# A change to a kernel

A Trainium2 kernel in raw Bass for eight cores. Each change is traced through the code before it is run; then its result is given, and at the end why.

## The reference

~~~python
import numpy as np
import jax
import jax.numpy as jnp
def _softmax(x, axis=-1):
    return jax.nn.softmax(x, axis=axis)
def _gelu(x):
    return jax.nn.gelu(x, approximate=True)
def _silu(x):
    return jax.nn.silu(x)
def _sigmoid(x):
    return jax.nn.sigmoid(x)
def _layernorm(x, axis=-1, eps=1e-5):
    m = jnp.mean(x, axis=axis, keepdims=True)
    v = jnp.var(x, axis=axis, keepdims=True)
    return (x - m) / jnp.sqrt(v + eps)
def _scatter_add(tgt, idx, src, axis=0):
    return tgt.at[idx].add(src)
def _segment_sum(src, seg, n):
    return jax.ops.segment_sum(src, seg, n)
kernel_name = 'mk_seq_preln_d1_jaxref_1024_a85ac7'
def setup_inputs(seed: int = 0):
    np.random.seed(seed)
    _w = jnp.asarray
    def _L0_attn_setup():
        import jax, jax.numpy as jnp
        import numpy as np
        N_HEAD = 16
        key = jax.random.key(seed)
        ks = jax.random.split(key, 5)
        B, T, C = (4, 1024, 1024)
        d = C // N_HEAD
        x = jax.random.normal(ks[0], (B, T, C), dtype=jnp.float32)
        w_attn = jax.random.normal(ks[1], (C, 3 * C), dtype=jnp.float32) * 0.02
        w_proj = jax.random.normal(ks[2], (C, C), dtype=jnp.float32) * 0.02
        embk = 0.02 * jax.random.normal(ks[3], (T, d), dtype=jnp.float32)
        embv = 0.02 * jax.random.normal(ks[4], (T, d), dtype=jnp.float32)
        return {'x': x, 'w_attn': w_attn, 'w_proj': w_proj, 'embk': embk, 'embv': embv}
    _L0_attn_in = _L0_attn_setup()
    def _L0_ffn_setup():
        import jax, jax.numpy as jnp
        import numpy as np
        B, S, D, H, E = (4, 2048, 1024, 2048, 8)
        key = jax.random.key(seed)
        ks = jax.random.split(key, 8)
        scale = 0.02
        return {'x': jax.random.normal(ks[0], (B, S, D), dtype=jnp.float32), 'Wr': jax.random.normal(ks[1], (D, E), dtype=jnp.float32) * scale, 'br': jnp.zeros((E,), dtype=jnp.float32), 'W1': jax.random.normal(ks[2], (E, D, H), dtype=jnp.float32) * scale, 'b1': jnp.zeros((E, H), dtype=jnp.float32), 'W2': jax.random.normal(ks[3], (E, H, D), dtype=jnp.float32) * scale, 'b2': jnp.zeros((E, D), dtype=jnp.float32)}
    _L0_ffn_in = _L0_ffn_setup()
    _d = {
        "L0_attn_x": _L0_attn_in["x"],
        "L0_attn_w_attn": _L0_attn_in["w_attn"],
        "L0_attn_w_proj": _L0_attn_in["w_proj"],
        "L0_attn_embk": _L0_attn_in["embk"],
        "L0_attn_embv": _L0_attn_in["embv"],
        "L0_ffn_Wr": _L0_ffn_in["Wr"],
        "L0_ffn_br": _L0_ffn_in["br"],
        "L0_ffn_W1": _L0_ffn_in["W1"],
        "L0_ffn_b1": _L0_ffn_in["b1"],
        "L0_ffn_W2": _L0_ffn_in["W2"],
        "L0_ffn_b2": _L0_ffn_in["b2"],
    }
    _x0 = _d["L0_attn_x"]
    _d["L0_attn_x"] = jax.random.normal(jax.random.fold_in(jax.random.key(seed), 1), (8, 2048, 1024), dtype=_x0.dtype)
    del _x0
    return _d
def reference(L0_attn_x, L0_attn_w_attn, L0_attn_w_proj, L0_attn_embk, L0_attn_embv, L0_ffn_Wr, L0_ffn_br, L0_ffn_W1, L0_ffn_b1, L0_ffn_W2, L0_ffn_b2):
    def _L0_attn_ref(x, w_attn, w_proj, embk, embv):
        import jax, jax.numpy as jnp
        import numpy as np
        N_HEAD = 16
        B, T, C = x.shape
        H = N_HEAD
        d = C // H
        qkv = x @ w_attn
        q, k, v = jnp.split(qkv, 3, axis=2)
        q = q.reshape(B, T, H, d).transpose(0, 2, 1, 3)
        k = k.reshape(B, T, H, d).transpose(0, 2, 1, 3)
        v = v.reshape(B, T, H, d).transpose(0, 2, 1, 3)
        idx = jnp.arange(T)
        rel = jnp.tril(idx[:, None] - idx[None, :])
        rk = embk[rel]
        rv = embv[rel]
        scale = 1.0 / np.sqrt(d).astype(np.float32)
        att = jnp.einsum('bhtd,bhsd->bhts', q, k) * scale + jnp.einsum('bhtd,tsd->bhts', q, rk)
        causal = idx[None, :] <= idx[:, None]
        att = jnp.where(causal[None, None], att, -jnp.inf)
        att = jax.nn.softmax(att, axis=-1)
        y = jnp.einsum('bhts,bhsd->bhtd', att, v) + jnp.einsum('bhts,tsd->bhtd', att, rv)
        y = y.transpose(0, 2, 1, 3).reshape(B, T, C)
        return y @ w_proj
    def _L0_ffn_ref(x, Wr, br, W1, b1, W2, b2):
        import jax, jax.numpy as jnp
        import numpy as np
        B, S, D, H, E = (4, 2048, 1024, 2048, 8)
        d = x.shape[-1]
        tokens = x.reshape(-1, d)
        logits = tokens @ Wr + br
        probs = jax.nn.softmax(logits, axis=-1)
        expert = jnp.argmax(probs, axis=-1)
        max_prob = jnp.take_along_axis(probs, expert[:, None], axis=-1)
        h = jax.nn.relu(jnp.einsum('td,edh->teh', tokens, W1) + b1[None])
        y = jnp.einsum('teh,ehd->ted', h, W2) + b2[None]
        out = jnp.take_along_axis(y, expert[:, None, None], axis=1)[:, 0, :]
        return (out * max_prob).reshape(x.shape)
    x = L0_attn_x
    x = x + _L0_attn_ref(_layernorm(x, axis=-1), L0_attn_w_attn, L0_attn_w_proj, L0_attn_embk, L0_attn_embv)
    x = x + _L0_ffn_ref(_layernorm(x, axis=-1), L0_ffn_Wr, L0_ffn_br, L0_ffn_W1, L0_ffn_b1, L0_ffn_W2, L0_ffn_b2)
    return x
~~~

## The kernel

This version passes the check below. Parts that the changes do not touch are left out, as marked.

~~~python
import numpy as np
import ml_dtypes
import concourse.bass as bass
import concourse.mybir as mybir
from concourse.bass_utils import run_bass_kernel_spmd
from concourse.bass import AP
from contextlib import ExitStack
F32 = mybir.dt.float32
U32 = mybir.dt.uint32
I32 = mybir.dt.int32
BF16 = mybir.dt.bfloat16
AF = mybir.ActivationFunctionType
ALU = mybir.AluOpType
AXX = mybir.AxisListType.X
T = 2048
C = 1024
NT = 16
HD = 2048
NE = 8
NEGBIG = -1.0e30
NV = 256
# ... lines 22 to 24 left out
WR = 1280
PAD = 384
# ... lines 27 to 38 stand in the diff
        self.uses = [0] * size
        self.n = 0
# ... lines 41 to 111 left out
def build():
    nc = bass.Bass("TRN2", target_bir_lowering=False)
    x_in = nc.dram_tensor("x", [T, C], F32, kind="ExternalInput").ap()
    w_attn = nc.dram_tensor("w_attn", [C, 3 * C], F32, kind="ExternalInput").ap()
# ... lines 116 to 126 stand in the diff
    pcol_in = nc.dram_tensor("pcol", [128, 2], F32, kind="ExternalInput").ap()
# ... lines 128 to 138 stand in the diff
    stage1 = projection_order()
    stage2 = attention_order()
# ... lines 141 to 143 left out
    grp_no = {}
    for kind, a, b in stage1 + stage2:
        if kind in ("k", "qk"):
            banks.take((kind, a, b))
        elif kind in ("q", "v", "r"):
# ... lines 149 to 154 left out
        elif kind in ("yt", "xt"):
# ... lines 156 to 163 left out
    with ExitStack() as gctx:
        E = gctx.enter_context
        def sem(name):
            return E(nc.semaphore(name))
        eye_sb = E(nc.sbuf_tensor("eye_sb", [128, 128], BF16))
        upper_sb = E(nc.sbuf_tensor("upper_sb", [128, 128], BF16))
        onesm_sb = E(nc.sbuf_tensor("onesm_sb", [128, 128], BF16))
        crow_sb = E(nc.sbuf_tensor("crow_sb", [128, NCROW], F32))
# ... lines 172 to 174 left out
        wr_sb = E(nc.sbuf_tensor("wr_sb", [128, 64], BF16))
        ekr_sb = E(nc.sbuf_tensor("ekr_sb", [128, ND], BF16))
        evf_sb = E(nc.sbuf_tensor("evf_sb", [128, 64], F32))
        st_sb = E(nc.sbuf_tensor("st_sb", [128, 64], F32))
        cst_sb = E(nc.sbuf_tensor("cst_sb", [128, 8], F32))
# ... lines 180 to 184 left out
        s_const = sem("s_const")
        s_ms = sem("s_ms")
# ... lines 187 to 189 left out
        s_xsz = sem("s_xsz")
# ... lines 191 to 202 left out
        s_exp = sem("s_exp")
        s_pw = [sem(f"s_pw{k}") for k in range(4)]
        s_bt = [sem(f"s_bt{k}") for k in range(3)]
        s_av = sem("s_av")
        s_yr = sem("s_yr")
# ... lines 208 to 215 left out
        s_bld = sem("s_bld")
        s_rt = sem("s_rt")
# ... lines 218 to 234 stand in the diff
        with ExitStack() as actx:
            A = actx.enter_context
            q_sb = A(nc.sbuf_tensor("q_sb", [128, NT * XW], BF16))
# ... lines 238 to 244 stand in the diff
                B = p1.enter_context
                xnT = B(nc.sbuf_tensor("xnT", [128, 2 * 8 * 512], BF16))
                wqkv_sb = B(nc.sbuf_tensor("wqkv_sb", [128, 8 * 3072], BF16))
# ... lines 248 to 255 stand in the diff
            bt_sb = A(nc.sbuf_tensor("bt_sb", [128, 6 * ND], BF16))
            s_sb = A(nc.sbuf_tensor("s_sb", [128, 2 * T], F32))
            wproj_sb = A(nc.sbuf_tensor("wproj_sb", [128, 8 * C], BF16))
            y_sb = A(nc.sbuf_tensor("y_sb", [128, C], BF16))
            yT_sb = A(nc.sbuf_tensor("yT_sb", [128, C], BF16))
            ps_s = [A(nc.psum_tensor(f"ps_s{k}", [128, 512], F32)) for k in range(4)]
            ps_t = [A(nc.psum_tensor(f"ps_t{k}", [128, 1024], BF16)) for k in range(2)]
# ... lines 263 to 277 stand in the diff
            r16_sb = A(nc.sbuf_tensor("r16_sb", [128, 5 * 16], F32))
            r8_sb = A(nc.sbuf_tensor("r8_sb", [128, 4 * 8], F32))
            cmp_sb = A(nc.sbuf_tensor("cmp_sb", [128, 8 * 23], F32))
            eb_sb = A(nc.sbuf_tensor("eb_sb", [128, 3 * NB], F32))
            pos_sb = A(nc.sbuf_tensor("pos_sb", [128, NT], U32))
# ... lines 283 to 289 stand in the diff
        def xt(i):
            return xt_sb[:, (i % 2) * C:(i % 2 + 1) * C]
# ... lines 292 to 295 left out
        def xn2(i):
            return q_sb[:, i * XW:i * XW + C]
# ... lines 298 to 321 left out
        def key_chunks(v):
            return chunks((v // 16 + 1) * 128)
        def count(u, ring, by=16):
            return by * (u // ring + 1)
        def w1(q, k0, k1):
            return w_sb[:, q * 32768 + k0 * HD:q * 32768 + k1 * HD]
# ... lines 328 to 338 stand in the diff
            return AP(t16.tensor, t16.offset, [t16.ap[0], [1, NT], [0, 8]])
# ... lines 340 to 353 stand in the diff
        def bank_ready(eng, key):
            k, use = bank_of[key]
            eng.wait_ge(s_full[k], use + 1)
            return k
        def tbank_ready(eng, key):
            k, use = tbanks.at[key]
            eng.wait_ge(s_tfull[k], use + 1)
            return k
        def first_stage_over(eng):
# ... lines 363 to 369 stand in the diff
                if t >= 2:
                    sp.wait_ge(s_xn, t - 1)
                sp.dma_start(out=xt(t), in_=x_in[t * 128:(t + 1) * 128, :]).then_inc(s_x[t % 2], 16)
# ... lines 373 to 375 left out
                sp.dma_start(out=rs[n * 128:(n + 1) * 128, 0:128], in_=zero_sb[:, 0:128]).then_inc(s_neg, 16)
            for n in range(NSLOT * 2):
# ... lines 378 to 384 stand in the diff
                if kind in ("rw", "rd", "pw", "bt"):
# ... lines 386 to 417 left out
                elif kind == "bt":
# ... lines 419 to 421 left out
                    for hh in range(2):
                        row = ((u % NSLOT) * 2 + hh) * 128
# ... lines 424 to 426 left out
                elif kind == "xl":
# ... lines 428 to 430 left out
                    sp.dma_start(out=xt(i), in_=x_in[i * 128:(i + 1) * 128, :]).then_inc(s_xq[i % 2], 16)
                elif kind == "xst":
# ... lines 433 to 458 stand in the diff
                o = (n % 2) * 32
                act.wait_ge(s_st, 3 * (n + 1))
                act.activation(st_sb[:, o + 16:o + 17], st_sb[:, o + 14:o + 15], AF.Ln, bias=cst_sb[:, 0:1]).then_inc(s_rs, 1)
# ... lines 462 to 485 left out
            for kind, u, b in stage2:
# ... lines 487 to 515 left out
                elif kind == "xt":
                    k = tbank_ready(act, ("xt", u))
                    bank_ready(act, ("proj", u, 1))
                    act.copy(yT_sb[:], ps_t[k][:]).then_inc(s_tfree[k], 1)
# ... lines 520 to 532 stand in the diff
            w = min(8, v // 16 + 1 - 8 * g) * 128
            k = tbank_ready(eng, ("t", key))
# ... lines 535 to 537 left out
        def vector_prog(dve):
            dve.memset(cst_sb[:, 0:1], 1e-5).then_inc(s_ms, 1)
            dve.memset(cst_sb[:, 1:2], -0.5).then_inc(s_ms, 1)
            dve.memset(cst_sb[:, 2:3], 0.0).then_inc(s_ms, 1)
            dve.memset(cst_sb[:, 3:4], 0.125).then_inc(s_ms, 1)
# ... lines 543 to 548 stand in the diff
            dve.wait_ge(s_fill, 1)
            dve.memset(fill_sb[:, C + 2:C + 4].bitcast(U32), OUT).then_inc(s_fill, 1)
# ... lines 551 to 585 left out
            for kind, u, b in stage2:
                if kind == "qk":
# ... lines 588 to 599 left out
                    if e <= lo:
                        zero = rel(u, -1, 0)
                        bias = AP(zero.tensor, zero.offset, [zero.ap[0], [0, e - a]])
                    else:
                        bias = rel(u, a - lo, e - lo)
# ... lines 605 to 631 left out
                    norm_stats(NT + u, x)
# ... lines 633 to 640 stand in the diff
                    dve.tensor_tensor(lg_sb[:, u * 8:(u + 1) * 8], ps_s[k][:, 0:8], br_sb[:], ALU.add).then_inc(s_free[k], 1)
# ... lines 642 to 658 left out
            dve.tensor_copy(AP(q_f, 512, [[NT * XW // 2, 128], [XW // 2, NT]]), gate16).then_inc(s_rt, 1)
            dve.tensor_copy(AP(q_i, 513, [[NT * XW // 2, 128], [XW // 2, NT]]), tokid_sb[:]).then_inc(s_rt, 1)
# ... lines 661 to 671 stand in the diff
            c8 = cmp_sb[:, 0:64].rearrange("p (e f) -> p e f", f=8)
            dve.tensor_tensor(c8, AP(nb8.tensor, nb8.offset, [nb8.ap[0], [0, 8], [1, 8]]),
                              low88.rearrange("p (e f) -> p e f", f=8), ALU.mult).then_inc(s_rt, 1)
            dve.wait_ge(s_rt, 15)
            dve.tensor_reduce(end8, c8, axis=AXX, op=ALU.add).then_inc(s_rt, 1)
# ... lines 677 to 683 stand in the diff
            dve.tensor_tensor(lg_sb[:], lg_sb[:], oh_sb[:], ALU.mult).then_inc(s_rt, 1)
            dve.wait_ge(s_rt, 20)
            dve.tensor_reduce(pos16, per_tile(lg_sb[:]), axis=AXX, op=ALU.add).then_inc(s_rt, 1)
# ... lines 687 to 698 left out
            dve.tensor_scalar(wf, same, float(OUT), pcol_sb[:, 0:1], ALU.mult, ALU.add).then_inc(s_rt, 1)
            dve.wait_ge(s_rt, 28)
            dve.scalar_tensor_tensor(widx_sb[:], eb, 128.0, wf, ALU.mult, ALU.add).then_inc(s_rt, 1)
# ... lines 702 to 727 stand in the diff
                if use > 0:
# ... lines 729 to 735 left out
            def transposes(key, src, n):
                k = tbank_free(key)
                for cb in range(n):
                    ins = pe.transpose(ps_t[k][:, cb * 128:(cb + 1) * 128], src[:, cb * 128:(cb + 1) * 128], eye_sb[:])
                ins.then_inc(s_tfull[k], 1)
            pe.wait_ge(s_const, NCONST)
            for kind, g, p in stage1:
# ... lines 743 to 753 left out
                for kk in range(8):
                    xcol = (g % 2) * 4096 + kk * 512
                    if kind == "v":
                        ins = pe.matmul(ps_s[k][:], xnT[:, xcol + (p // 2) * 128:xcol + (p // 2 + 1) * 128],
                                        wqkv_sb[:, kk * 3072 + 2 * C + (p % 2) * 512:kk * 3072 + 2 * C + (p % 2 + 1) * 512],
                                        start=(kk == 0), stop=(kk == 7))
                    else:
                        wcol = kk * 3072 + (C if kind == "k" else 0) + p * 128
                        ins = pe.matmul(ps_s[k][:], wqkv_sb[:, wcol:wcol + 128], xnT[:, xcol:xcol + 512],
# ... lines 763 to 768 left out
            for kind, u, b in stage2:
# ... lines 770 to 810 left out
                elif kind == "proj":
# ... lines 812 to 815 left out
                    for dc in range(2):
                        k = bank_free(("proj", u, dc))
                        for kk in range(8):
                            ins = pe.matmul(ps_s[k][:], yT_sb[:, kk * 128:(kk + 1) * 128],
# ... lines 820 to 825 left out
                elif kind == "lg":
# ... lines 827 to 829 left out
                    for kk in range(8):
                        ins = pe.matmul(ps_s[k][:, 0:8], yT_sb[:, kk * 128:(kk + 1) * 128], wr_sb[:, kk * 8:(kk + 1) * 8],
# ... lines 832 to 835 left out
            for d in range(1, 17):
                ins = pe.matmul(ps_rank[:, d * 8:136], onesm_sb[:], oh_sb[:, 0:(17 - d) * 8],
                                start=False, stop=(d == 16), skip_group_check=True)
            ins.then_inc(s_rank, 1)
            def onehot(n):
                b = steps[n]
                return ohx_sb[:, b * 128:(b + 1) * 128]
# ... lines 843 to 860 stand in the diff
                pe.wait_ge(s_free[k], banks.uses[k])
                pe.wait_ge(s_free[2 + k], rbanks.uses[k])
# ... lines 863 to 890 stand in the diff
            gp.dma_start(out=ekr32[0:64, :], in_=ekr_in).then_inc(s_const, 16)
            gp.dma_start(out=ekr32[64:128, :], in_=ekr_in).then_inc(s_const, 16)
            for j in range(3):
# ... lines 894 to 896 left out
                if j == 0:
                    gp.dma_start(out=evr32.rearrange("p (n d) -> p n d", d=64),
                                 in_=evr_in.rearrange("(n p) d -> p n d", p=128)).then_inc(s_const, 16)
                    gp.dma_start(out=evf_sb[:], in_=AP(evr_in.tensor, 0, [[0, 128], [1, 64]])).then_inc(s_const, 16)
                    gp.dma_start(out=upper_sb[:], in_=upper_in).then_inc(s_const, 16)
                    gp.dma_start(out=crow_sb[:], in_=AP(crow_in.tensor, 0, [[0, 128], [1, NCROW]])).then_inc(s_const, 16)
# ... lines 903 to 912 stand in the diff
            gp.tensor_copy(btab_sb[0:8, :], bt32_sb[0:8, :]).then_inc(s_btab, 1)
            gp.tensor_copy(btab_sb[32:40, :], bt32_sb[32:40, :]).then_inc(s_btab, 1)
            gp.wait_ge(s_btab, 3)
            gp.tensor_tensor(bt32_sb[32:40, :], bt32_sb[32:40, :], btab_sb[32:40, :], ALU.subtract).then_inc(s_btab, 1)
            gp.wait_ge(s_btab, 4)
# ... lines 918 to 941 stand in the diff
                                      q_sb[:, i * XW:(i + 1) * XW].bitcast(I32), None,
# ... lines 943 to 980 stand in the diff
        with nc.Block() as block:
# ... lines 982 to 987 left out
    return nc
# ... lines 989 to 995 stand in the diff
    pcol[32:40, 1] = np.arange(8)
# ... lines 997 to 1002 stand in the diff
        _BUILD_CACHE["nc"] = build()
    return _BUILD_CACHE["nc"]
def kernel(L0_attn_x, L0_attn_w_attn, L0_attn_w_proj, L0_attn_embk, L0_attn_embv,
           L0_ffn_Wr, L0_ffn_br, L0_ffn_W1, L0_ffn_b1, L0_ffn_W2, L0_ffn_b2):
    x = np.ascontiguousarray(np.asarray(L0_attn_x, dtype=np.float32))
    w_attn = np.ascontiguousarray(np.asarray(L0_attn_w_attn, dtype=np.float32))
# ... lines 1009 to 1019 stand in the diff
    evr = np.ascontiguousarray(embv[far_first])
    nc = _get_nc()
    common = dict(w_attn=w_attn, w_proj=w_proj, ekr=ekr, evr=evr,
                  wr=wr, br=br, w1=w1, b1=b1, w2=w2, b2=b2,
# ... lines 1024 to 1027 left out
~~~

## The check

Each version is built for the chip and then run in the instruction-level simulator with its race detector on. The run must end, and the outputs must be finite and agree with the reference within bounds. A version can fail by a data race, a semaphore race, a deadlock, NaN or inf, wrong values, a read of memory that it has not written, or a refusal by the build. The simulator fills memory that was never written with NaN and refuses most reads of bytes that still belong to an earlier tile.

## Change 1, to the kernel above

~~~diff
--- before.py
+++ after.py
@@ -27,12 +27,13 @@
 NSLOT = 8
 R_AHEAD = 10
 Y_LAG = 8
-NB = 23
-NA = 12
+NB = 15
+NA = 8
 XW = 1040
 OUT = 1 << 20
-NCONST = 15 * 16
-NCROW = 8 + 15 + 64 + NB
+NCONST = 13 * 16
+NCROW = 8 + 7 + 64 + NB
+WP = 4
 class Ring:
     def __init__(self, size):
         self.at = {}
@@ -116,11 +117,11 @@
     w_proj = nc.dram_tensor("w_proj", [C, C], F32, kind="ExternalInput").ap()
     ekr_in = nc.dram_tensor("ekr", [64, ND], F32, kind="ExternalInput").ap()
     evr_in = nc.dram_tensor("evr", [ND, 64], F32, kind="ExternalInput").ap()
-    wr_in = nc.dram_tensor("wr", [C, NE], F32, kind="ExternalInput").ap()
+    wr_in = nc.dram_tensor("wr", [128, 64], F32, kind="ExternalInput").ap()
     br_in = nc.dram_tensor("br", [1, NE], F32, kind="ExternalInput").ap()
-    w1_in = nc.dram_tensor("w1", [NE, C, HD], F32, kind="ExternalInput").ap()
-    b1_in = nc.dram_tensor("b1", [NE, HD], F32, kind="ExternalInput").ap()
-    w2_in = nc.dram_tensor("w2", [NE, HD, C], F32, kind="ExternalInput").ap()
+    w1_in = nc.dram_tensor("w1", [NE * 128, 8 * HD], F32, kind="ExternalInput").ap()
+    b1_in = nc.dram_tensor("b1", [NE * 128, 16], F32, kind="ExternalInput").ap()
+    w2_in = nc.dram_tensor("w2", [NE * 128, 16 * C], F32, kind="ExternalInput").ap()
     b2_in = nc.dram_tensor("b2", [NE, C], F32, kind="ExternalInput").ap()
     eye_bf = nc.dram_tensor("eye_bf", [128, 128], BF16, kind="ExternalInput").ap()
     crow_in = nc.dram_tensor("crow", [1, NCROW], F32, kind="ExternalInput").ap()
@@ -128,11 +129,9 @@
     tokid_in = nc.dram_tensor("tokid", [128, NT], I32, kind="ExternalInput").ap()
     upper_in = nc.dram_tensor("upper", [128, 128], BF16, kind="ExternalInput").ap()
     y_out = nc.dram_tensor("y", [T, C], F32, kind="ExternalOutput").ap()
-    w1b = nc.dram_tensor("w1b", [NE * 128, 8 * HD], BF16, kind="Internal").ap()
-    w2b = nc.dram_tensor("w2b", [NE * 128, 16 * C], BF16, kind="Internal").ap()
-    xs_w = nc.dram_tensor("xs", [NB * 128, XW // 2], I32, kind="Internal").ap()
+    xs_w = nc.dram_tensor("xs", [NB * 256, XW // 2], I32, kind="Internal").ap()
     xs = xs_w.bitcast(BF16)
-    btab = nc.dram_tensor("btab", [40, HD + C], BF16, kind="Internal").ap()
+    btab = nc.dram_tensor("btab", [40, C], BF16, kind="Internal").ap()
     x_spill = nc.dram_tensor("x_spill", [T, C], F32, kind="Internal").ap()
     rs = nc.dram_tensor("rs", [NSLOT * 2 * 128, WR], BF16, kind="Internal").ap()
     bm = nc.dram_tensor("bm", [NSLOT * 2 * 128, WR], BF16, kind="Internal").ap()
@@ -218,17 +217,15 @@
         s_rexp = sem("s_rexp")
         s_rank = sem("s_rank")
         s_scat = sem("s_scat")
-        s_wb = sem("s_wb")
         s_wf = [sem(f"s_wf{k}") for k in range(2)]
         s_w1 = [sem(f"s_w1{k}") for k in range(2)]
         s_w2 = [sem(f"s_w2{k}") for k in range(2)]
+        s_b1 = [sem(f"s_b1{k}") for k in range(2)]
         s_xb = [sem(f"s_xb{k}") for k in range(3)]
         s_meta = [sem(f"s_meta{k}") for k in range(4)]
         s_xg = [sem(f"s_xg{k}") for k in range(3)]
         s_h = sem("s_h")
         s_relu = sem("s_relu")
-        s_t = sem("s_t")
-        s_hT = sem("s_hT")
         s_o = sem("s_o")
         s_ev = sem("s_ev")
         s_y = [sem(f"s_y{k}") for k in range(3)]
@@ -238,7 +235,7 @@
             pt_sb = A(nc.sbuf_tensor("pt_sb", [128, 3 * 1024], BF16))
             neg_sb = A(nc.sbuf_tensor("neg_sb", [128, 128], BF16))
             evr_sb = A(nc.sbuf_tensor("evr_sb", [128, 8 * 64], BF16))
-            A(nc.sbuf_tensor("gap_sb", [128, 128], BF16))
+            gap_sb = A(nc.sbuf_tensor("gap_sb", [128, 128], BF16))
             k_sb = A(nc.sbuf_tensor("k_sb", [128, 8 * T], BF16))
             v_sb = A(nc.sbuf_tensor("v_sb", [128, 16 * C], BF16))
             with ExitStack() as p1:
@@ -248,8 +245,8 @@
                 xn_sb = B(nc.sbuf_tensor("xn_sb", [128, 2 * C], BF16))
                 zero_sb = B(nc.sbuf_tensor("zero_sb", [128, WR // 2], BF16))
                 fill_sb = B(nc.sbuf_tensor("fill_sb", [128, XW], BF16))
-                btab_sb = B(nc.sbuf_tensor("btab_sb", [40, HD + C], BF16))
-                bt32_sb = B(nc.sbuf_tensor("bt32_sb", [40, HD + C], F32))
+                btab_sb = B(nc.sbuf_tensor("btab_sb", [40, C], BF16))
+                bt32_sb = B(nc.sbuf_tensor("bt32_sb", [40, C], F32))
             rel_sb = A(nc.sbuf_tensor("rel_sb", [128, 6 * (PAD + NK)], BF16))
             prv_sb = A(nc.sbuf_tensor("prv_sb", [128, 4 * ND], BF16))
             p_sb = A(nc.sbuf_tensor("p_sb", [128, 2 * 2 * T], BF16))
@@ -263,15 +260,14 @@
             ps_y = [A(nc.psum_tensor(f"ps_y{k}", [128, 512], F32)) for k in range(2)]
         with ExitStack() as fctx:
             A = fctx.enter_context
-            h_sb = A(nc.sbuf_tensor("h_sb", [128, 2 * HD], BF16))
-            hT_sb = A(nc.sbuf_tensor("hT_sb", [128, 2 * HD], BF16))
-            xg_sb = A(nc.sbuf_tensor("xg_sb", [128, 3 * C], F32))
-            o_sb = A(nc.sbuf_tensor("o_sb", [128, 3 * C], F32))
+            hT_sb = A(nc.sbuf_tensor("hT_sb", [128, 2 * 4096], BF16))
+            xg_sb = A(nc.sbuf_tensor("xg_sb", [128, 3 * 2 * C], F32))
             w_sb = A(nc.sbuf_tensor("w_sb", [128, 2 * 32768], BF16))
             ohx_sb = A(nc.sbuf_tensor("ohx_sb", [40, NB * 128], BF16))
-            bias_sb = A(nc.sbuf_tensor("bias_sb", [40, HD + C], BF16))
-            xb_sb = A(nc.sbuf_tensor("xb_sb", [128, 3 * C], BF16))
-            meta_sb = A(nc.sbuf_tensor("meta_sb", [128, 4 * 2], I32))
+            bias_sb = A(nc.sbuf_tensor("bias_sb", [40, C], BF16))
+            b1_sb = A(nc.sbuf_tensor("b1_sb", [128, 2 * 16], F32))
+            xb_sb = A(nc.sbuf_tensor("xb_sb", [128, 3 * 2 * C], BF16))
+            meta_sb = A(nc.sbuf_tensor("meta_sb", [128, 4 * 4], I32))
             d_sb = A(nc.sbuf_tensor("d_sb", [128, 128], F32))
             pr_sb = A(nc.sbuf_tensor("pr_sb", [128, 128], F32))
             oh_sb = A(nc.sbuf_tensor("oh_sb", [128, 128], BF16))
@@ -283,7 +279,7 @@
             widx_sb = A(nc.sbuf_tensor("widx_sb", [128, NB], U32))
         steps = [(n % 2) * NA + n // 2 for n in range(NB)]
         last_group = max(grp_no, key=grp_no.get)
-        N_MS = 9
+        N_MS = 10
         N_NEG = NSLOT * 2 * 16
         q_f = q_sb[:].bitcast(F32).tensor
         q_i = q_sb[:].bitcast(I32).tensor
@@ -328,11 +324,18 @@
         def w2(q, m0, m1):
             return w_sb[:, q * 32768 + 16384 + m0 * C:q * 32768 + 16384 + m1 * C]
         def xb(n):
-            return xb_sb[:, (n % 3) * C:(n % 3 + 1) * C]
-        def meta_gate(n):
-            return meta_sb[:, (n % 4) * 2:(n % 4) * 2 + 1].bitcast(F32)
-        def meta_token(n):
-            return meta_sb[:, (n % 4) * 2 + 1:(n % 4) * 2 + 2].bitcast(U32)
+            return xb_sb[:, (n % 3) * 2 * C:(n % 3 + 1) * 2 * C]
+        def hT(n, m):
+            return hT_sb[:, (n % 2) * 4096 + m * 256:(n % 2) * 4096 + (m + 1) * 256]
+        def xg(n, half):
+            o = (n % 3 * 2 + half) * C
+            return xg_sb[:, o:o + C]
+        def meta_gate(n, half):
+            o = (n % 4 * 2 + half) * 2
+            return meta_sb[:, o:o + 1].bitcast(F32)
+        def meta_token(n, half):
+            o = (n % 4 * 2 + half) * 2
+            return meta_sb[:, o + 1:o + 2].bitcast(U32)
         def per_tile(t):
             return t.rearrange("p (i e) -> p i e", e=8)
         def spread_e(t16):
@@ -340,14 +343,14 @@
         def spread_i(t8):
             return AP(t8.tensor, t8.offset, [t8.ap[0], [0, NT], [1, 8]])
         iota8 = crow_sb[:, 0:8]
-        thr15 = crow_sb[:, 8:23]
-        low88 = crow_sb[:, 23:87]
-        bidx = crow_sb[:, 87:87 + NB]
+        thr7 = crow_sb[:, 8:15]
+        low88 = crow_sb[:, 15:79]
+        bidx = crow_sb[:, 79:79 + NB]
         mx16, sum16, gate16, v16, pos16 = [r16_sb[:, k * 16:(k + 1) * 16] for k in range(5)]
         nb8, end8, s8, n8 = [r8_sb[:, k * 8:(k + 1) * 8] for k in range(4)]
         eb, same, wf = [eb_sb[:, k * NB:(k + 1) * NB] for k in range(3)]
-        ps_lg = ps_y[0]
         ps_rank = ps_y[1]
+        ps_o = [ps_t[0][:].bitcast(F32), ps_t[1][:].bitcast(F32), ps_y[0][:], ps_y[1][:]]
         def bank_done(eng, key):
             k, use = bank_of[key]
             eng.wait_ge(s_free[k], use + 1)
@@ -363,7 +366,7 @@
             bank_ready(eng, ("v", 3, 7))
             eng.wait_ge(s_neg, 2 * N_NEG)
             eng.wait_ge(s_zero, N_NEG)
-            eng.wait_ge(s_xsz, 16 * NB)
+            eng.wait_ge(s_xsz, 16 * 2 * NB)
             eng.wait_ge(s_bst, 16)
         def sync_prog(sp):
             for t in range(NT):
@@ -378,7 +381,7 @@
                 sp.dma_start(out=bm[n * 128:(n + 1) * 128, :].rearrange("p (n c) -> p n c", n=2),
                              in_=AP(zero_sb[:].tensor, 0, [[WR // 2, 128], [0, 2], [1, WR // 2]])).then_inc(s_zero, 16)
             sp.wait_ge(s_fill, 2)
-            for b in range(NB):
+            for b in range(2 * NB):
                 sp.dma_start(out=xs_w[b * 128:(b + 1) * 128, :], in_=fill_sb[:].bitcast(I32)).then_inc(s_xsz, 16)
             for kind, u, b in stage2:
                 i = u // 8 if kind in ("rw", "rd", "pw", "bt") else u
@@ -433,26 +436,25 @@
                     bank_done(sp, ("proj", i, 0))
                     bank_done(sp, ("proj", i, 1))
                     sp.dma_start(out=x_spill[i * 128:(i + 1) * 128, :], in_=xt(i)).then_inc(s_spill[i % 2], 16)
-                elif kind == "av" and u == last_group:
-                    sp.wait_ge(s_wb, 16 * 128)
-                    sp.wait_ge(s_av, len(grp_no))
-                    sp.dma_start(out=w1(0, 0, 8), in_=w1b[0:128, :]).then_inc(s_wf[0], 16)
-                    sp.dma_start(out=w2(0, 0, 16), in_=w2b[0:128, :]).then_inc(s_wf[1], 16)
             sp.wait_ge(s_rt, 1)
             sp.wait_ge(s_bst, 16)
             sp.dma_start(out=bias_sb[:], in_=btab).then_inc(s_bld, 16)
             sp.wait_ge(s_scat, 16 * NT)
             for n, b in enumerate(steps):
                 if n >= 4:
-                    sp.wait_ge(s_y[(n - 4) % 3], 16 * ((n - 4) // 3 + 1))
-                sp.dma_start(out=meta_sb[:, (n % 4) * 2:(n % 4 + 1) * 2],
-                             in_=xs_w[b * 128:(b + 1) * 128, C // 2:C // 2 + 2]).then_inc(s_meta[n % 4], 16)
+                    sp.wait_ge(s_y[(n - 4) % 3], 32 * ((n - 4) // 3 + 1))
+                for half in range(2):
+                    row = b * 256 + half * 128
+                    sp.dma_start(out=meta_sb[:, (n % 4 * 2 + half) * 2:(n % 4 * 2 + half) * 2 + 2],
+                                 in_=xs_w[row:row + 128, C // 2:C // 2 + 2]).then_inc(s_meta[n % 4], 16)
                 if n >= 3:
-                    sp.wait_ge(s_h, 4 * (n - 2))
-                sp.dma_start(out=xb(n).rearrange("p (k t) -> p k t", k=8), in_=xs[b * 128:(b + 1) * 128, 0:C],
-                             transpose=True).then_inc(s_xb[n % 3], 16)
+                    sp.wait_ge(s_h, 16 * (n - 2))
+                for half in range(2):
+                    row = b * 256 + half * 128
+                    sp.dma_start(out=xb(n).rearrange("p (k t) -> p k t", k=8)[:, :, half * 128:(half + 1) * 128],
+                                 in_=xs[row:row + 128, 0:C], transpose=True).then_inc(s_xb[n % 3], 16)
             for k in range(3):
-                sp.wait_ge(s_y[k], 16 * ((NB - k + 2) // 3))
+                sp.wait_ge(s_y[k], 32 * ((NB - k + 2) // 3))
         def scalar_prog(act):
             act.wait_ge(s_ms, N_MS)
             def norm_scale(n):
@@ -520,13 +522,15 @@
             act.wait_ge(s_rt, 3)
             act.activation(pr_sb[:], d_sb[:], AF.Exp, bias=cst_sb[:, 2:3]).then_inc(s_rexp, 1)
             for n in range(NB):
-                for c in range(4):
-                    act.wait_ge(s_h, 4 * n + c + 1)
-                    if n >= 2:
-                        act.wait_ge(s_t, 2 * (n - 1))
-                    act.activation(AP(h_sb[:].tensor, (n % 2) * HD + c * 32, [[2 * HD, 128], [128, 16], [1, 32]]),
-                                   ps_s[c][:].rearrange("p (a m) -> p m a", m=16), AF.Relu,
-                                   bias=cst_sb[:, 2:3]).then_inc(s_relu, 1)
+                q = n % 2
+                act.wait_ge(s_b1[q], 16 * (n // 2 + 1))
+                for m in range(16):
+                    if m % 2 == 0:
+                        act.wait_ge(s_h, 16 * n + m + 2)
+                    if n >= 2 and m == 0:
+                        act.wait_ge(s_o, 4 * (n - 1))
+                    act.activation(hT(n, m), ps_s[m // 2 % 4][:, m % 2 * 256:m % 2 * 256 + 256], AF.Relu,
+                                   bias=b1_sb[:, q * 16 + m:q * 16 + m + 1]).then_inc(s_relu, 1)
         def copy_group(eng, copy, key):
             n = grp_no[key]
             v, g = key
@@ -543,6 +547,7 @@
             dve.memset(onesm_sb[:], 1.0).then_inc(s_ms, 1)
             dve.memset(zero_sb[:], 0.0).then_inc(s_ms, 1)
             dve.memset(neg_sb[:], NEGBIG).then_inc(s_ms, 1)
+            dve.memset(gap_sb[:], 0.0).then_inc(s_ms, 1)
             dve.memset(AP(q_sb[:].tensor, C + 4, [[NT * XW, 128], [XW, NT], [1, XW - C - 4]]), 0.0).then_inc(s_ms, 1)
             dve.memset(sum_sb[:], 0.0).then_inc(s_ms, 1)
             dve.memset(fill_sb[:], 0.0).then_inc(s_fill, 1)
@@ -633,8 +638,7 @@
                 elif kind == "norm":
                     o = (u % 2) * 32
                     dve.wait_ge(s_rs, 2 * (NT + u) + 2)
-                    dve.tensor_scalar(xn2(u).rearrange("p (k a) -> p k a", k=8), xt(u).rearrange("p (a k) -> p k a", k=8),
-                                      st_sb[:, o + 13:o + 14], st_sb[:, o + 15:o + 16],
+                    dve.tensor_scalar(xn2(u), xt(u), st_sb[:, o + 13:o + 14], st_sb[:, o + 15:o + 16],
                                       ALU.subtract, ALU.mult).then_inc(s_xn2, 1)
                 elif kind == "lg":
                     k = bank_ready(dve, ("lg", u))
@@ -661,11 +665,11 @@
             dve.wait_ge(s_rank, 1)
             dve.tensor_copy(n8, ps_rank[:, 128:136]).then_inc(s_rt, 1)
             dve.wait_ge(s_rt, 11)
-            c15 = cmp_sb[:, 0:120].rearrange("p (e k) -> p e k", k=15)
-            dve.tensor_tensor(c15, AP(n8.tensor, n8.offset, [n8.ap[0], [1, 8], [0, 15]]),
-                              AP(thr15.tensor, thr15.offset, [thr15.ap[0], [0, 8], [1, 15]]), ALU.is_gt).then_inc(s_rt, 1)
+            c7 = cmp_sb[:, 0:56].rearrange("p (e k) -> p e k", k=7)
+            dve.tensor_tensor(c7, AP(n8.tensor, n8.offset, [n8.ap[0], [1, 8], [0, 7]]),
+                              AP(thr7.tensor, thr7.offset, [thr7.ap[0], [0, 8], [1, 7]]), ALU.is_gt).then_inc(s_rt, 1)
             dve.wait_ge(s_rt, 12)
-            dve.tensor_reduce(nb8, c15, axis=AXX, op=ALU.add).then_inc(s_rt, 1)
+            dve.tensor_reduce(nb8, c7, axis=AXX, op=ALU.add).then_inc(s_rt, 1)
             dve.wait_ge(s_rt, 13)
             dve.tensor_scalar(nb8, nb8, 1.0, None, ALU.add).then_inc(s_rt, 1)
             dve.wait_ge(s_rt, 14)
@@ -677,7 +681,7 @@
             dve.wait_ge(s_rt, 16)
             dve.tensor_tensor(s8, end8, nb8, ALU.subtract).then_inc(s_rt, 1)
             dve.wait_ge(s_rt, 17)
-            dve.tensor_scalar(s8, s8, 128.0, None, ALU.mult).then_inc(s_rt, 1)
+            dve.tensor_scalar(s8, s8, 256.0, None, ALU.mult).then_inc(s_rt, 1)
             dve.wait_ge(s_rt, 18)
             dve.tensor_tensor(per_tile(lg_sb[:]), per_tile(ps_rank[:, 0:128]), spread_i(s8), ALU.add).then_inc(s_rt, 1)
             dve.wait_ge(s_rt, 19)
@@ -702,26 +706,14 @@
             dve.tensor_scalar(ohx_sb[:].rearrange("p (b t) -> p b t", t=128),
                               AP(eb.tensor, eb.offset, [[3 * NB, 40], [1, NB], [0, 128]]),
                               pcol_sb[0:40, 1:2], None, ALU.is_equal).then_inc(s_rt, 1)
-            def out_rows(n):
-                for dc in range(2):
-                    dve.wait_ge(s_o, 2 * n + dc + 1)
-                    if dc == 0:
-                        dve.wait_ge(s_xg[n % 3], 16 * (n // 3 + 1))
-                        if n >= 3:
-                            dve.wait_ge(s_y[n % 3], 16 * (n // 3))
-                    cols = slice((n % 3) * C + dc * 512, (n % 3) * C + (dc + 1) * 512)
-                    dve.scalar_tensor_tensor(o_sb[:, cols], ps_y[dc][:], meta_gate(n), xg_sb[:, cols],
-                                             ALU.mult, ALU.add).then_inc(s_ev, 1)
             for n in range(NB):
-                if n >= 1:
-                    out_rows(n - 1)
-                for hf in range(2):
-                    dve.wait_ge(s_t, 2 * n + hf + 1)
-                    if n >= 2:
-                        dve.wait_ge(s_o, 2 * (n - 1))
-                    dve.tensor_copy(hT_sb[:, (n % 2) * HD + hf * 1024:(n % 2) * HD + (hf + 1) * 1024],
-                                    ps_t[hf][:]).then_inc(s_hT, 1)
-            out_rows(NB - 1)
+                dve.wait_ge(s_xg[n % 3], 32 * (n // 3 + 1))
+                for half in range(2):
+                    for dc in range(2):
+                        dve.wait_ge(s_o, 4 * n + 2 * half + dc + 1)
+                        o = xg(n, half)[:, dc * 512:(dc + 1) * 512]
+                        dve.scalar_tensor_tensor(o, ps_o[2 * half + dc], meta_gate(n, half), o,
+                                                 ALU.mult, ALU.add).then_inc(s_ev, 1)
         def tensor_prog(pe):
             def bank_free(key):
                 k, use = bank_of[key]
@@ -843,18 +835,19 @@
             def second(n):
                 q = n % 2
                 if n == 0:
-                    pe.wait_ge(s_wf[1], 16)
+                    pe.wait_ge(s_wf[1], 16 * WP)
                 else:
-                    pe.wait_ge(s_w2[q], 16 * ((n + 1) // 2))
-                pe.wait_ge(s_hT, 2 * n + 2)
-                for dc in range(2):
-                    if n >= 1:
-                        pe.wait_ge(s_ev, 2 * (n - 1) + dc + 1)
-                    for m in range(16):
-                        pe.matmul(ps_y[dc][:], hT_sb[:, (n % 2) * HD + m * 128:(n % 2) * HD + (m + 1) * 128],
-                                  w2(q, m, m + 1)[:, dc * 512:(dc + 1) * 512], start=(m == 0), stop=False)
-                    pe.matmul(ps_y[dc][:], onehot(n), bias_sb[:, HD + dc * 512:HD + (dc + 1) * 512],
-                              start=False, stop=True).then_inc(s_o, 1)
+                    pe.wait_ge(s_w2[q], 16 * WP * ((n + 1) // 2))
+                pe.wait_ge(s_relu, 16 * n + 16)
+                for half in range(2):
+                    for dc in range(2):
+                        if n >= 1:
+                            pe.wait_ge(s_ev, 4 * (n - 1) + 2 * half + dc + 1)
+                        for m in range(16):
+                            pe.matmul(ps_o[2 * half + dc], hT(n, m)[:, half * 128:(half + 1) * 128],
+                                      w2(q, m, m + 1)[:, dc * 512:(dc + 1) * 512], start=(m == 0), stop=False)
+                        pe.matmul(ps_o[2 * half + dc], onehot(n), bias_sb[:, dc * 512:(dc + 1) * 512],
+                                  start=False, stop=True).then_inc(s_o, 1)
             pe.wait_ge(s_rt, 30)
             pe.wait_ge(s_bld, 16)
             for k in range(2):
@@ -863,28 +856,20 @@
             for n in range(NB):
                 q = n % 2
                 if n == 0:
-                    pe.wait_ge(s_wf[0], 16)
+                    pe.wait_ge(s_wf[0], 16 * WP)
                 else:
-                    pe.wait_ge(s_w1[q], 16 * ((n + 1) // 2))
-                pe.wait_ge(s_xb[n % 3], 16 * (n // 3 + 1))
-                for c in range(4):
-                    if n >= 1:
-                        pe.wait_ge(s_relu, 4 * (n - 1) + c + 1)
+                    pe.wait_ge(s_w1[q], 16 * WP * ((n + 1) // 2))
+                pe.wait_ge(s_xb[n % 3], 32 * (n // 3 + 1))
+                for m in range(16):
+                    if m % 2 == 0 and 16 * n + m >= 8:
+                        pe.wait_ge(s_relu, 16 * n + m - 6)
                     for kk in range(8):
-                        pe.matmul(ps_s[c][:], xb(n)[:, kk * 128:(kk + 1) * 128],
-                                  w1(q, kk, kk + 1)[:, c * 512:(c + 1) * 512], start=(kk == 0), stop=False)
-                    pe.matmul(ps_s[c][:], onehot(n), bias_sb[:, c * 512:(c + 1) * 512],
-                              start=False, stop=True).then_inc(s_h, 1)
+                        ins = pe.matmul(ps_s[m // 2 % 4][:, m % 2 * 256:m % 2 * 256 + 256],
+                                        w1(q, kk, kk + 1)[:, m * 128:(m + 1) * 128],
+                                        xb(n)[:, kk * 256:(kk + 1) * 256], start=(kk == 0), stop=(kk == 7))
+                    ins.then_inc(s_h, 1)
                 if n >= 1:
                     second(n - 1)
-                pe.wait_ge(s_relu, 4 * n + 4)
-                for hf in range(2):
-                    if n >= 1:
-                        pe.wait_ge(s_hT, 2 * (n - 1) + hf + 1)
-                    for m in range(8 * hf, 8 * hf + 8):
-                        ins = pe.transpose(ps_t[hf][:, (m % 8) * 128:(m % 8 + 1) * 128],
-                                           h_sb[:, (n % 2) * HD + m * 128:(n % 2) * HD + (m + 1) * 128], eye_sb[:])
-                    ins.then_inc(s_t, 1)
             second(NB - 1)
         def gpsimd_prog(gp):
             gp.dma_start(out=eye_sb[:], in_=eye_bf).then_inc(s_const, 16)
@@ -903,10 +888,9 @@
                     gp.dma_start(out=pcol_sb[:], in_=pcol_in).then_inc(s_const, 16)
                     gp.dma_start(out=tokid_sb[:], in_=tokid_in).then_inc(s_const, 16)
                     gp.dma_start(out=br_sb[:], in_=AP(br_in.tensor, 0, [[0, 128], [1, NE]])).then_inc(s_const, 16)
-                    gp.dma_start(out=wr_sb[:], in_=AP(wr_in.tensor, 0, [[64, 128], [1, 64]])).then_inc(s_const, 16)
+                    gp.dma_start(out=wr_sb[:], in_=wr_in).then_inc(s_const, 16)
                     for r in (0, 32):
-                        gp.dma_start(out=bt32_sb[r:r + 8, 0:HD], in_=b1_in).then_inc(s_const, 16)
-                        gp.dma_start(out=bt32_sb[r:r + 8, HD:HD + C], in_=b2_in).then_inc(s_const, 16)
+                        gp.dma_start(out=bt32_sb[r:r + 8, :], in_=b2_in).then_inc(s_const, 16)
             gp.memset(btab_sb[:], 0.0).then_inc(s_btab, 1)
             gp.wait_ge(s_btab, 1)
             gp.wait_ge(s_const, NCONST)
@@ -918,24 +902,21 @@
             gp.tensor_copy(btab_sb[32:40, :], bt32_sb[32:40, :]).then_inc(s_btab, 1)
             gp.wait_ge(s_btab, 5)
             gp.dma_start(out=btab, in_=btab_sb[:]).then_inc(s_bst, 16)
-            def weights_to_bf16(c0, c1):
-                for c in range(c0, c1):
-                    gp.dma_start(out=AP(w1b.tensor, c * 128 * HD, [[HD, 128], [1, HD]]),
-                                 in_=AP(w1_in.tensor, c * 128 * HD, [[HD, 128], [1, HD]])).then_inc(s_wb, 16)
-                    gp.dma_start(out=AP(w2b.tensor, c * 128 * HD, [[HD, 128], [1, HD]]),
-                                 in_=AP(w2_in.tensor, c * 128 * HD, [[HD, 128], [1, HD]])).then_inc(s_wb, 16)
-            bank_ready(gp, ("q", 3, 0))
             first_stage_over(gp)
             for k in range(8):
                 gp.dma_start(out=wproj_sb[:, k * C:(k + 1) * C], in_=w_proj[k * 128:(k + 1) * 128, :]).then_inc(s_wp, 16)
-            for i in range(16):
-                for h in range(0, 16, 4):
-                    gp.wait_ge(s_exp, 16 * i + h + 1)
-                    weights_to_bf16(4 * i + h // 4, 4 * i + h // 4 + 1)
-            reg_sorted = gp.to_reg(NB * 128 - 1)
+            bank_ready(gp, ("qk", NV - 1, len(key_chunks(NV - 1)) - 1))
+            for k in range(WP):
+                gp.dma_start(out=w1(0, 8 // WP * k, 8 // WP * (k + 1)), in_=w1_in[0:128, 16384 // WP * k:16384 // WP * (k + 1)]
+                             ).then_inc(s_wf[0], 16)
+            gp.wait_ge(s_av, len(grp_no))
+            for k in range(WP):
+                gp.dma_start(out=w2(0, 16 // WP * k, 16 // WP * (k + 1)), in_=w2_in[0:128, 16384 // WP * k:16384 // WP * (k + 1)]
+                             ).then_inc(s_wf[1], 16)
+            reg_sorted = gp.to_reg(NB * 256 - 1)
             reg_expert = gp.to_reg(NE * 128 - 1)
             reg_token = gp.to_reg(T - 1)
-            gp.wait_ge(s_xsz, 16 * NB)
+            gp.wait_ge(s_xsz, 16 * 2 * NB)
             gp.wait_ge(s_rt, 22)
             for i in range(NT):
                 gp.indirect_dma_start(xs_w, bass.IndirectOffsetOnAxis(pos_sb[:, i:i + 1], 0),
@@ -943,38 +924,49 @@
                                       bounds_check=reg_sorted, oob_is_err=False).then_inc(s_scat, 16)
             def weights1(n):
                 b = steps[n]
-                gp.indirect_dma_start(w1(n % 2, 0, 8), None, w1b, bass.IndirectOffsetOnAxis(widx_sb[:, b:b + 1], 0),
-                                      bounds_check=reg_expert, oob_is_err=False).then_inc(s_w1[n % 2], 16)
+                for k in range(WP):
+                    gp.indirect_dma_start(w1(n % 2, 8 // WP * k, 8 // WP * (k + 1)), None, w1_in,
+                                          bass.IndirectOffsetOnAxis(widx_sb[:, b:b + 1], 0), element_offset=16384 // WP * k,
+                                          bounds_check=reg_expert, oob_is_err=False).then_inc(s_w1[n % 2], 16)
             def weights2(n):
                 b = steps[n]
-                gp.indirect_dma_start(w2(n % 2, 0, 16), None, w2b, bass.IndirectOffsetOnAxis(widx_sb[:, b:b + 1], 0),
-                                      bounds_check=reg_expert, oob_is_err=False).then_inc(s_w2[n % 2], 16)
+                for k in range(WP):
+                    gp.indirect_dma_start(w2(n % 2, 16 // WP * k, 16 // WP * (k + 1)), None, w2_in,
+                                          bass.IndirectOffsetOnAxis(widx_sb[:, b:b + 1], 0), element_offset=16384 // WP * k,
+                                          bounds_check=reg_expert, oob_is_err=False).then_inc(s_w2[n % 2], 16)
+            def biases1(n):
+                b = steps[n]
+                gp.indirect_dma_start(b1_sb[:, n % 2 * 16:n % 2 * 16 + 16], None, b1_in,
+                                      bass.IndirectOffsetOnAxis(widx_sb[:, b:b + 1], 0),
+                                      bounds_check=reg_expert, oob_is_err=False).then_inc(s_b1[n % 2], 16)
             def rows_out(n):
-                gp.wait_ge(s_ev, 2 * n + 2)
-                gp.indirect_dma_start(y_out, bass.IndirectOffsetOnAxis(meta_token(n), 0),
-                                      o_sb[:, (n % 3) * C:(n % 3 + 1) * C], None,
-                                      bounds_check=reg_token, oob_is_err=False).then_inc(s_y[n % 3], 16)
+                for half in range(2):
+                    gp.wait_ge(s_ev, 4 * n + 2 * half + 2)
+                    gp.indirect_dma_start(y_out, bass.IndirectOffsetOnAxis(meta_token(n, half), 0), xg(n, half), None,
+                                          bounds_check=reg_token, oob_is_err=False).then_inc(s_y[n % 3], 16)
             gp.wait_ge(s_rt, 29)
-            gp.wait_ge(s_wb, 16 * 128)
-            gp.wait_ge(s_yr, NV)
+            biases1(0)
+            biases1(1)
             weights1(1)
             weights2(1)
             gp.wait_ge(s_scat, 16 * NT)
             for k in range(2):
                 gp.wait_ge(s_spill[k], 16 * NT // 2)
             for n in range(NB):
-                gp.wait_ge(s_meta[n % 4], 16 * (n // 4 + 1))
+                gp.wait_ge(s_meta[n % 4], 32 * (n // 4 + 1))
                 if n >= 3:
-                    gp.wait_ge(s_ev, 2 * (n - 2))
-                gp.indirect_dma_start(xg_sb[:, (n % 3) * C:(n % 3 + 1) * C], None, x_spill,
-                                      bass.IndirectOffsetOnAxis(meta_token(n), 0),
-                                      bounds_check=reg_token, oob_is_err=False).then_inc(s_xg[n % 3], 16)
+                    gp.wait_ge(s_y[n % 3], 32 * (n // 3))
+                for half in range(2):
+                    gp.indirect_dma_start(xg(n, half), None, x_spill, bass.IndirectOffsetOnAxis(meta_token(n, half), 0),
+                                          bounds_check=reg_token, oob_is_err=False).then_inc(s_xg[n % 3], 16)
                 if n + 2 < NB:
-                    gp.wait_ge(s_h, 4 * (n + 1))
+                    gp.wait_ge(s_h, 16 * (n + 1))
                     weights1(n + 2)
+                    gp.wait_ge(s_relu, 16 * (n + 1))
+                    biases1(n + 2)
                 if n >= 1:
                     if n + 1 < NB:
-                        gp.wait_ge(s_o, 2 * n)
+                        gp.wait_ge(s_o, 4 * n)
                         weights2(n + 1)
                     rows_out(n - 1)
             rows_out(NB - 1)
@@ -989,7 +981,7 @@
 def _host_consts():
     bf = ml_dtypes.bfloat16
     eye = np.eye(128, dtype=np.float32).astype(bf)
-    crow = np.concatenate([np.arange(8) - 8, 128 * np.arange(1, 16), np.tril(np.ones((8, 8))).reshape(-1),
+    crow = np.concatenate([np.arange(8) - 8, 256 * np.arange(1, 8), np.tril(np.ones((8, 8))).reshape(-1),
                            np.arange(NB)]).astype(np.float32)[None]
     pcol = np.stack([np.arange(128), np.full(128, -1)], axis=1).astype(np.float32)
     pcol[0:8, 1] = np.arange(8)
@@ -997,6 +989,9 @@
     tokid = (np.arange(NT)[None] * 128 + np.arange(128)[:, None]).astype(np.int32)
     upper = np.triu(np.ones((128, 128), dtype=np.float32), 1).astype(bf)
     return dict(eye_bf=eye, crow=crow, pcol=pcol, tokid=tokid, upper=upper)
+def by_partition(w, n):
+    w = np.asarray(w, dtype=np.float32)
+    return np.ascontiguousarray(w.reshape(w.shape[0], n, 128, w.shape[2]).transpose(0, 2, 1, 3).reshape(w.shape[0] * 128, -1))
 _BUILD_CACHE = {}
 def _get_nc():
     if "nc" not in _BUILD_CACHE:
@@ -1009,11 +1004,11 @@
     w_proj = np.ascontiguousarray(np.asarray(L0_attn_w_proj, dtype=np.float32))
     embk = np.asarray(L0_attn_embk, dtype=np.float32)
     embv = np.asarray(L0_attn_embv, dtype=np.float32)
-    wr = np.ascontiguousarray(np.asarray(L0_ffn_Wr, dtype=np.float32))
+    wr = by_partition(np.asarray(L0_ffn_Wr)[None], C // 128)
     br = np.ascontiguousarray(np.asarray(L0_ffn_br, dtype=np.float32).reshape(1, NE))
-    w1 = np.ascontiguousarray(np.asarray(L0_ffn_W1, dtype=np.float32))
-    b1 = np.ascontiguousarray(np.asarray(L0_ffn_b1, dtype=np.float32))
-    w2 = np.ascontiguousarray(np.asarray(L0_ffn_W2, dtype=np.float32))
+    w1 = by_partition(L0_ffn_W1, C // 128)
+    b1 = by_partition(np.asarray(L0_ffn_b1)[:, :, None], HD // 128)
+    w2 = by_partition(L0_ffn_W2, HD // 128)
     b2 = np.ascontiguousarray(np.asarray(L0_ffn_b2, dtype=np.float32))
     far_first = ND - 1 - np.arange(ND)
     ekr = np.ascontiguousarray(embk[far_first].T)
~~~

### Trace

1. The diff, in order:
   - Constants: NB 15, NA 8, NCONST 13*16, NCROW 8+7+64+15 = 94, WP 4.
   - DRAM: `wr`, `w1`, `b1`, `w2` reshaped; `w1b` and `w2b` removed; `xs` has NB*256 rows; `btab` has C columns.
   - Semaphores: `s_b1` added; `s_wb`, `s_t`, `s_hT` removed.
   - SBUF: `gap_sb` named; `h_sb` and `o_sb` removed; `hT_sb`, `xg_sb`, `xb_sb`, `meta_sb` enlarged; `b1_sb` new.
   - N_MS 10; helpers; `ps_o` made of four banks.
   - SP, ACT, DVE, PE and GpSimd loops work on 256 rows per step; weights are cast while gathered.
   - Host: `by_partition`.

2. Is 15 blocks enough? Each expert takes 1 + #{n > 256k, k=1..7}. The total is at most 8 + floor((2048-8)/256) = 15. `steps` gives even trips blocks 0..7 and odd trips 8..14, which is all 15. The crow slices 0:8, 8:15, 15:79 and 79:94 match the host concatenation. `s8*256` suits 256-row blocks, and the scatter bound is 3839 against 3840 rows. Closed.

3. Initialisation of `xs`: 30 fills give 480, and both waits are `16 * 2 * NB` = 480. Constant loads drop by two (`b1` at r=0 and 32), so 15 becomes 13. Exactly one memset is added, so N_MS is 10.

4. Layout. `xn2(u)` is now plain, so the transpose gives partition p and block k for column k*128+p. `by_partition` puts W1 row k*128+p at partition p, block k. Wr becomes [128, 64] on the same rule. b1 becomes [e*128+p, m] = b1[e, m*128+p], which matches output partition p of `w1[..][:, m*128:(m+1)*128]` as stationary operand. W2 row m*128+p matches `hT(n, m)`. The orders agree throughout.

5. Overlay. The attention prefix is q 33280 + pt 6144 + neg 256 + evr 1024 + gap 256 = 40960 bytes. The new prefix is hT 16384 + xg 24576 = 40960. So w1 slot 0 (32768 bytes) is exactly `k_sb`, and w2 slot 0 is exactly `v_sb`. Net growth elsewhere, stage 1's `btab_sb` and `bt32_sb` (which shrink) aside: ohx -2048, bias -4096, b1 +128, xb +6144, meta +32, eb -96, widx -32, crow -64, about -32 bytes. Space is unchanged.

6. Can the early `w1(0, ...)` load hit live keys? It waits for the last chunk of qk 255 (four chunks, index 3). The Trainium skill's TensorE page says matmuls complete in program order, so earlier qk reads are over if that is the last qk issued. `attention_order` is left out. The w2 load waits `s_av >= len(grp_no)`, as the removed SP block did.

7. Removed waits on GpSimd: `("q", 3, 0)`, `s_exp`, `s_yr`, `s_wb`. Does the wproj load over stage-1 buffers lose an order? `first_stage_over` still waits for `("v", 3, 7)`; whether a q projection follows that is in the unprinted order. The removed wait named only p=0, so it did not by itself state the end of all q work. `s_yr` guarded slot 1, but `s_rt >= 29` follows the logits of all tiles, which need every projection and hence every y. No printed line shows a break.

8. Padding rows: an out-of-range token leaves `xg` unwritten, and DVE then reads the bytes of q, pt, neg, evr or gap. `gap_sb` was never written before, and its new memset closes that. fp32 words made of finite bf16 pairs are finite, the gate is 0, and the store skips those rows.

9. PSUM in h. Bank m//2%4 holds two 256-column groups. The odd m's `start` clears bits only after the even group has finished, and data stays, as the Trainium skill's PSUM page says. ACT waits `16n+m+2` at even m, so both halves are done. PE before m=8, n=0 waits relu 2 (m 0 and 1 read). At n=1, m=0 it waits 10, so m 8 and 9, the last users of bank 0, are out. At n=14, m=14 it waits 232 = 16*14+8, covering m 6 and 7. The collision closes.

10. `ps_o`: `ps_t` viewed as fp32 is 512 columns, one bank each. First use follows `s_rt >= 30`, after the logits' transposes were consumed and `ps_rank` read. Reuse waits `4(n-1)+2*half+dc+1`, matching DVE's order.

11. hT: ACT at n=2 waits `s_o >= 4`, which is second(0) finished; `second(n)` waits `16n+16`. b1: slot n%2 is refilled after `s_relu >= 16(n+1)`, and ACT waits `16*(n//2+1)`.

12. Is b1 slot 0 actually written? `biases1(0)` reads `widx` of block 0, whose weights were formerly loaded directly. Were `same` 1 there, the gather would be skipped and NaN would reach ACT. The lines that form `same` are left out; block 0 has no predecessor, so 0 is the natural value, but it is not shown. Block 8 must already be 0 because `weights1(1)` relies on it. Later skips keep the predecessor's bias in the same slot, as for the weights.

13. Weights: four pieces of 4096 elements, `element_offset` 0, 4096, 8192, 12288; waits `64*((n+1)//2)`. For n=1 and 2 that is 64, for n=3 128, for n=14 448. fp32 to bf16 is a cast on the GpSimd queue, which the Trainium skill's DMA page allows there. Slot reuse waits `s_h >= 16(n+1)` and `s_o >= 4n`.

14. Could the queues cycle? GpSimd trip n waits h(n) (weights issued at trip n-2), relu(n), and second(n-1), whose w2 went out at trip n-2. Then `rows_out(n-1)` follows DVE. The gather at n=3 waits `s_y[0] >= 32`, from rows_out(0), issued at trip 1. SP's meta 4 waits the same. At the end SP waits 32*5 on each ring. No cycle.

15. DMA transposes: only SP issues them; two per trip write alternate 128-column parts with k step 256. Element (p, k, half*128+t) is what PE reads at `kk*256`. Slot 0 starts 178048 bytes into the region, a multiple of 32. PE waits 32 per use, and reuse waits `s_h >= 16(n-2)`.

16. Output: DVE updates `xg` in place after both gathers (32). `rows_out` waits each half's two increments, and the next gather into that slot waits the store. Closed.

17. Nothing printed breaks. The riskiest new access is ACT's `b1_sb` read, closed for ordering by `act.wait_ge(s_b1[q], ...)`; its remaining doubt is the unprinted block-0 mask, with the partial-row gather next. The forecast is a pass.

Verdict before the run: it passes the check (chance of passing: 75 in 100).

### Result

The version passed the check. It also gave the right result on a Trainium2 chip.

## Why change 1 passed

A near version produced NaN or inf:

~~~text
NonfiniteError: xg_sb has 8192 nan elements, 12.5%
~~~

From that version to this one:

~~~diff
--- before.py
+++ after.py
@@ -236,5 +236,5 @@
             neg_sb = A(nc.sbuf_tensor("neg_sb", [128, 128], BF16))
             evr_sb = A(nc.sbuf_tensor("evr_sb", [128, 8 * 64], BF16))
-            A(nc.sbuf_tensor("gap_sb", [128, 128], BF16))
+            gap_sb = A(nc.sbuf_tensor("gap_sb", [128, 128], BF16))
             k_sb = A(nc.sbuf_tensor("k_sb", [128, 8 * T], BF16))
             v_sb = A(nc.sbuf_tensor("v_sb", [128, 16 * C], BF16))
@@ -280,5 +280,5 @@
         steps = [(n % 2) * NA + n // 2 for n in range(NB)]
         last_group = max(grp_no, key=grp_no.get)
-        N_MS = 9
+        N_MS = 10
         N_NEG = NSLOT * 2 * 16
         q_f = q_sb[:].bitcast(F32).tensor
@@ -548,4 +548,5 @@
             dve.memset(zero_sb[:], 0.0).then_inc(s_ms, 1)
             dve.memset(neg_sb[:], NEGBIG).then_inc(s_ms, 1)
+            dve.memset(gap_sb[:], 0.0).then_inc(s_ms, 1)
             dve.memset(AP(q_sb[:].tensor, C + 4, [[NT * XW, 128], [XW, NT], [1, XW - C - 4]]), 0.0).then_inc(s_ms, 1)
             dve.memset(sum_sb[:], 0.0).then_inc(s_ms, 1)
~~~

The easiest break was the new place of `xg_sb`. `hT_sb` takes 2 * 4096 * 2 = 16384 bytes and `xg_sb` 24576, so `xg_sb` ends at byte 40960, exactly where the old tiles ended. The attention tiles before `gap_sb` take 33280 + 6144 + 256 + 1024 = 40704 bytes. `gap_sb` therefore lies under the last 256 bytes of `xg_sb`: slot 2, half 1, columns 960 to 1023.

Padding rows carry the token `OUT`. The gather skips them (`oob_is_err=False`), so DVE adds whatever the bytes held. Every other tile under `xg_sb` held finite data; `gap_sb` had no writer. `dve.memset(gap_sb[:], 0.0)`, with `N_MS = 10`, gives it one.

The near version lacks that line. Its 8192 NaN are 128 partitions * 64 fp32 words, 256 bytes each, and 12.5% of a [128, 512] operand. That fits the `dc` = 1 read of that half, likely with all 128 rows padding.

The old kernel had the gap under `o_sb`, which is written before it is stored, and its `xg_sb` lay wholly over `q_sb`. The deciding rule is the simulator's NaN fill, shown by the message, together with the code's skipped gather.

The trace in hindsight. Step 8 decided it: it names the padding rows, the unwritten gap and the memset that closes it, and step 5 gives the byte map. One claim of step 12 is false: that a skipped gather would bring NaN to ACT. `b1_sb` starts 177920 bytes into the region, over stage 1's `fill_sb` (bytes 177408 to 179488), which is memset, so a skip would leave stale bytes of earlier tiles and not the NaN fill. The 40960 bytes, 15 blocks, the relu waits 2, 10 and 232, and the weight waits 64, 128 and 448 all recount.

Step 17 ranked the `b1_sb` read above the gap, though the near run shows the gap to be the live risk. The simulator pass agrees with block 0's biases having been gathered.

Steps 6 and 7 rested on the unprinted `attention_order` and `projection_order`, step 12 on the unprinted lines forming `same`, and step 15's alignment on an unprinted region base. The pass found no fault in them.

To carry over. When tiles that reuse another stage's bytes grow or move, map them byte by byte onto the old tiles. For a gather that may skip rows, check that every underlying byte, unnamed spacer tiles included, has had a finite write.
